# A change to a kernel

A Trainium2 kernel in raw Bass. Each change is traced through the code before it is run; then its result is given, and at the end why.

## The inputs

From the reference program:

~~~python
kernel_name = 'mk_gnn_resnorm_d4_gnn_r8_d339b7'
~~~

The reference program's inputs, by name, type and shape:

~~~text
x: float32 [6250, 128]
src: int32 [106250]
dst: int32 [106250]
edge_type_4: int32 [106250]
edge_weight1: float32 [106250, 1]
node_type_3: int32 [6250]
L0_gnn_W: float32 [128, 128]
L0_gnn_W_self: float32 [128, 128]
L0_gnn_a_in: float32 [4, 64]
L0_gnn_a_out: float32 [4, 64]
L0_gnn_bias: float32 [128]
L0_gnn_ln_gamma: float32 [128]
L0_gnn_ln_beta: float32 [128]
L1_gnn_W_in: float32 [3, 128, 128]
L1_gnn_b_in: float32 [3, 128]
L1_gnn_Wk: float32 [2, 3, 128, 128]
L1_gnn_bk: float32 [2, 3, 128]
L1_gnn_Wq: float32 [2, 3, 128, 128]
L1_gnn_bq: float32 [2, 3, 128]
L1_gnn_Wv: float32 [2, 3, 128, 128]
L1_gnn_bv: float32 [2, 3, 128]
L1_gnn_Wa: float32 [2, 3, 128, 128]
L1_gnn_ba: float32 [2, 3, 128]
L1_gnn_a_rel: float32 [2, 4, 4, 32, 32]
L1_gnn_m_rel: float32 [2, 4, 4, 32, 32]
L1_gnn_mu: float32 [2, 4, 4]
L1_gnn_skip: float32 [2, 3]
L2_gnn_W: float32 [128, 128]
L2_gnn_b: float32 [128]
L3_gnn_edge_w: float32 [1, 128]
L3_gnn_edge_b: float32 [128]
L3_gnn_w1: float32 [128, 128]
L3_gnn_b1: float32 [128]
L3_gnn_w2: float32 [128, 128]
L3_gnn_b2: float32 [128]
L3_gnn_res_w: float32 [128, 128]
L3_gnn_res_b: float32 [128]
L3_gnn_eps: float32 [1]
L3_gnn_gamma: float32 [128]
L3_gnn_beta: float32 [128]
~~~

## The kernel

This version passes the check below. Parts that the changes do not touch are left out, as marked.

~~~python
from contextlib import ExitStack
import concourse.bass as bass
from concourse import mybir
P = 128
N = 6250
E = 106250
D = 128
H = 4
HD = D // H
R = 4
T = 3
NB = -(-N // P)
NP = NB * P
EC = -(-E // (P * 16)) * 16
assert P * EC >= E
CH = 8
GT = 7
# ... lines 18 to 22 left out
LB = 4
# ... lines 24 to 28 left out
SJ = 16
SN = CK // SJ
QH = 8
# ... lines 32 to 37 stand in the diff
ACT = mybir.ActivationFunctionType
AX = mybir.AxisListType
F32 = mybir.dt.float32
# ... lines 41 to 55 left out
    def sb(self, name, shape, dt=F32):
        return self.ctx.enter_context(self.nc.sbuf_tensor(f"{self.tag}_{name}", shape, dt))
    def ps(self, name, shape, dt=F32):
        return self.ctx.enter_context(self.nc.psum_tensor(f"{self.tag}_{name}", shape, dt))
    def sem(self, name):
        self.sems.append(self.nc.alloc_semaphore(f"{self.tag}_{name}"))
        return self.sems[-1]
    def block(self):
        return self.ctx.enter_context(self.nc.Block())
class Passed:
    def __init__(self, pool, sem):
        self.pool, self.sem = pool, sem
    def __call__(self):
        self.pool.sem_inc(self.sem, 1)
class Chain:
    def __init__(self, eng, sem):
        self.eng, self.sem, self.n = eng, sem, 0
# ... lines 73 to 105 left out
def cols3(ap):
    return ap.rearrange("p (a b) -> p a b", b=1)
def load_inputs(nc, g, a):
    with Space(nc, "ld") as s:
        loaded, made, chain = s.sem("loaded"), s.sem("made"), s.sem("chain")
        keys = s.sb("keys", [P, 3, EC], I32)
        weights = s.sb("weights", [P, EC])
        types = s.sb("types", [P, NB], I32)
# ... lines 114 to 131 left out
        def _(sp):
            sp.wait_ge(chain, 3)
            for k, src in ((1, a.dst), (0, a.src), (2, a.edge_type)):
                sp.dma_start(keys[0:full, k, :], src[0:full * EC].rearrange("(p c) -> p c", c=EC)).then_inc(loaded, 16)
# ... lines 136 to 141 left out
            with nc.allow_non_contiguous_dma(reason="one word a node, once"):
                sp.dma_start(types[:, 0:NB - 1], a.node_type[0:(NB - 1) * P].rearrange("(n p) -> p n", p=P)).then_inc(loaded, 16)
# ... lines 144 to 239 left out
def count_keys(nc, g, k, tag):
    with Space(nc, tag) as s:
        low, high, counted = s.sem("low"), s.sem("high"), s.sem("counted")
# ... lines 243 to 267 left out
        def _(act):
            for n in (0, 1):
                act.wait_ge(across, n + 1)
                act.activation(lows[:, n, 0:even, :].rearrange("p q w -> p (q w)"), px[:, n, 0:even * P], ACT.Copy)
                act.activation(lows[0:EC - even * P, n, even, :], px[0:EC - even * P, n, even * P:(even + 1) * P],
                               ACT.Copy).then_inc(lows_ok, 1)
        @block.vector
        def _(v):
            v.memset(zero[:, :], 0.0).then_inc(zeroed, 1)
            for c in range(NCH):
                if c >= 2:
                    v.wait_ge(counted, c - 1)
                compare(v, olo[:, c % 2, :, :], g.iota_b[:, :], digit_chunk(g, k, c, 0)).then_inc(low, 1)
# ... lines 281 to 286 left out
        def _(pe):
            pe.wait_ge(zeroed, 1)
            pe.matmul(pc[:, 0:NB], zero[:, :], zero[:, 0:NB], start=True, stop=False, skip_group_check=True)
            for c in range(NCH):
                pe.wait_ge(low, c + 1)
# ... lines 292 to 321 left out
    with nc.allow_non_contiguous_dma(reason="one word a partition, once"):
        sp.dma_start(b.prev[:, :], slots[0:P * EC, :].rearrange("(p c) w -> p c w", p=P)[:, 0, k:k + 1]).then_inc(b.loaded, 16)
def table_part(v, link, g, b, k, pb, i):
    F, t, small, diag, bc = b.F, b.t, b.small, b.diag, b.bc
    own = b.rec[:, :, k]
# ... lines 327 to 343 left out
    elif i == 5:
        v.tensor_scalar(diag[:, 0, :], g.ident[:, :], small[:, 0:1], None, ALU.mult)
        v.tensor_scalar(diag[:, 1, :], g.ident[:, :], own[:, 0:1], None, ALU.mult)
        v.tensor_scalar(diag[:, 2, :], g.ident[:, :], own[:, EC - 1:EC], None, ALU.mult).then_inc(b.ruled, 1)
# ... lines 348 to 396 left out
def place_edges(nc, g, k, slots, tag, blank=(), count=None, project=None):
    with Space(nc, tag) as s:
# ... lines 399 to 404 left out
        cleared, zeroed, waited = s.sem("cleared"), s.sem("zeroed"), s.sem("waited")
        olo = s.sb("olo", [P, 2, CH, P], BF16)
        ohi = s.sb("ohi", [P, HB, CH, NB], BF16)
        low = s.sb("low", [P, LB, CH, P], BF16)
# ... lines 409 to 431 left out
        if project is not None:
# ... lines 433 to 435 left out
            x_zero, loaded, gathered, across, typed, masks_out = (s.sem(x) for x in (
                "x_zero", "loaded", "gathered", "across", "typed", "masks_out"))
            x_turned, x_copied, made, scored, evac, packed = (s.sem(x) for x in (
                "x_turned", "x_copied", "made", "scored", "evac", "packed"))
# ... lines 440 to 446 stand in the diff
            xs = s.sb("xs", [P, 2, GT, D])
            xt = s.sb("xt", [P, 2, P])
            ht = s.sb("ht", [P, 2, P])
            row = s.sb("row", [P, 2, W0])
            first = s.sb("first", [P, H])
            p1 = s.ps("p1", [P, 512])
# ... lines 453 to 456 left out
        def _(sp):
            sp.wait_ge(zeroed, 2 if blank else 1)
            sp.dma_start(slots[0:1, :], edge[:, :]).then_inc(cleared, 16)
            n = 1
            for dst, w, whole in blank:
                step = EC * 4 // w
                body = dst[0:P * EC, :].rearrange("(p c) w -> p c w", p=P)
                for c in range(0, EC if whole else 0, step):
                    z = min(step, EC - c)
                    sp.dma_start(body[:, c:c + z, :], zrow[:, 0:z * w].rearrange("p (c w) -> p c w", w=w)).then_inc(cleared, 16)
                    n += 1
                sp.dma_start(dst[P * EC:P * EC + 1, :], zrow[0:1, 0:w]).then_inc(cleared, 16)
                n += 1
                spare = dst[P * EC + 1:dst.shape[0], :].rearrange("(n p) w -> p n w", p=P)
                for c in range(0, spare.shape[1], step):
                    z = min(step, spare.shape[1] - c)
                    sp.dma_start(spare[:, c:c + z, :], zrow[:, 0:z * w].rearrange("p (c w) -> p c w", w=w)).then_inc(cleared, 16)
                    n += 1
            if project is not None:
# ... lines 476 to 491 left out
                with nc.allow_non_contiguous_dma(reason="attention vectors into a block diagonal, once"):
                    for v_, vec in enumerate((a.a_in, a.a_out)):
                        for h in range(H):
                            for half in (0, 1):
                                col = (half * 2 + v_) * H + h
# ... lines 497 to 510 stand in the diff
                sp.wait_ge(stored[0], 16 * (NB - NB // 2))
                sp.wait_ge(stored[1], 16 * (NB // 2))
            sp.wait_ge(cleared, 16 * n)
        @block.vector
        def _(v):
# ... lines 516 to 566 left out
            def pack(n):
                b = n % 2
                v.wait_ge(scored, n + 1)
                if n >= 2:
                    v.wait_ge(stored[b], n // 2 * 16)
# ... lines 572 to 574 left out
                v.tensor_copy(row[:, b, D:D + 2 * H], p2[:, P + 2 * D:P + 2 * D + 2 * H]).then_inc(packed, 1)
# ... lines 576 to 599 left out
        def _(pe):
# ... lines 601 to 634 left out
            def turn_x(n):
# ... lines 636 to 644 left out
                pe.transpose(p1[:, 0:P], xs[:, n // GT % 2, n % GT, :], g.ident[:, :]).then_inc(x_turned, 1)
            def project_x(n):
# ... lines 647 to 649 left out
                if n >= 1:
                    pe.wait_ge(packed, n)
# ... lines 652 to 660 left out
            if project is not None:
                pe.wait_ge(gathered, 1)
                for t in range(T):
                    o = pe.transpose(p1[0:NB, t * P:(t + 1) * P], tmc[:, t, :], g.ident[:, :])
                o.then_inc(across, 1)
            for c in range(-2, NCH + 1):
# ... lines 667 to 681 left out
                if project is not None:
# ... lines 683 to 689 left out
                    if c == TAB0 + 5:
                        pe.wait_ge(b_.ruled, 1)
                        pe.wait_ge(x_copied, c // 2 + 1)
                        pe.matmul(p1[:, 0:3 * P], g.ones[:, :], b_.diag[:, :, :].rearrange("p a b -> p (a b)"),
                                  start=True, stop=True).then_inc(b_.spread, 1)
        @block.scalar
# ... lines 696 to 702 stand in the diff
                    act.wait_ge(apart, c - LB + 1)
                act.dma_start(low[:, c % LB, :, :].rearrange("p c w -> p (c w)"),
                              g.low_rows[k][c * CH:(c + 1) * CH, :].rearrange("(o c) w -> o (c w)", o=1).to_broadcast([P, CH * P])
                              ).then_inc(row_ok[c % LB], 16)
            def turned_digits(c):
# ... lines 708 to 711 left out
                act.activation(f, low[:, c % LB, :, :], ACT.Square, bias=g.minus[:, 0:1]).then_inc(apart, 1)
# ... lines 713 to 715 left out
                act.activation(otb[:, c % 2, :, :], f, ACT.Relu, bias=1.0, scale=-1.0).then_inc(low_b, 1)
                act.wait_ge(low_b, c + 1)
                act.activation(f, f, ACT.Relu, bias=1.0, scale=-1.0).then_inc(low_f, 1)
            for c in range(LB - 1):
                load_row(c)
            for c in range(-3, NCH + 1):
# ... lines 722 to 725 left out
                if project is not None and c >= 0 and c // 2 < NB:
                    n = c // 2
                    if c % 2 == 0:
# ... lines 729 to 731 left out
                        act.activation(xt[:, n % 2, :], p1[:, 0:P], ACT.Copy).then_inc(x_copied, 1)
                    else:
                        act.wait_ge(made, n + 1)
                        act.activation(ht[:, n % 2, :], p2[:, 0:P], ACT.Copy).then_inc(evac, 1)
        @block.gpsimd
        def _(pool):
# ... lines 738 to 740 left out
            for c in range(NCH):
# ... lines 742 to 747 left out
                if project is not None and c % 2 == 1 and 0 <= (c - 5) // 2 < NB:
                    n = (c - 5) // 2
                    pool.wait_ge(packed, n + 1)
# ... lines 751 to 787 left out
def attention_sweep(nc, g, k, table, width, index, score, voff, array, out, tag):
    dots = score is None
    with Space(nc, tag) as s:
# ... lines 791 to 794 left out
        stored = [s.sem(f"stored{b}") for b in (0, 1)]
        first_ok, back, waited = s.sem("first_ok"), s.sem("back"), s.sem("waited")
        G = s.sb("G", [P, GR, CK, width])
# ... lines 798 to 818 left out
        W = AW[:, cell:cell + H * CK].rearrange("p (h c) -> p h c", h=H)
        QS = s.ps("QS", [P, QH, D])
        LB = s.ps("LB", [P, 512])
        L = LB[:, 0:H * (CK + 1)].rearrange("p (h c) -> p h c", h=H)
        pr, pt, pa = (AW[:, q * 512:(q + 1) * 512] for q in range(3))
        X = s.sb("X", [P, 2, H, HD + 1, CK + 1])
# ... lines 825 to 831 left out
        def _(pool):
# ... lines 833 to 843 left out
            for b in (0, 1):
                pool.wait_ge(stored[b], 16 * SN * (NCK // 2))
# ... lines 846 to 854 left out
        def _(sp):
# ... lines 856 to 866 left out
            for c in range(NCK):
# ... lines 868 to 870 left out
                for j in range(0, CK, SJ):
                    sp.dma_start(rows_out[:, c * CK + j:c * CK + j + SJ, :], ROW[:, c % 2, j:j + SJ, :]).then_inc(stored[c % 2], 16)
            for b in (0, 1):
                sp.wait_ge(stored[b], 16 * SN * (NCK // 2))
        @block.scalar
        def _(act):
            act.wait_ge(init, 1)
            def flags(c):
                if c >= 2:
                    act.wait_ge(shifted, c - 1)
                act.activation(FL[:, c % 2, :, 1:CK + 1],
                               g.FNEG[:, k, c * CK:(c + 1) * CK].rearrange("p (o c) -> p o c", o=1).to_broadcast([P, H, CK]),
                               ACT.Copy).then_inc(flagged, 1)
            def turn_values(c):
# ... lines 885 to 887 left out
                act.activation(VT[:, c % 2, :, :], G[:, c % GR, :, voff:voff + D].rearrange("p c w -> p w c"), ACT.Copy).then_inc(turned_v, 1)
            def powers(c):
# ... lines 890 to 896 left out
                act.activation(X[:, c % 2, :, HD, 1:CK + 1], DW[:, c % 2, :, 1:CK + 1], ACT.Exp).then_inc(powered, 1)
            def rows_of(c):
                act.wait_ge(summed, c + 1)
                if c >= 2:
                    act.wait_ge(stored[c % 2], 16 * SN * (c // 2))
                act.activation(ROW[:, c % 2, :, D + H:RO], M[:, c % 2, :, 1:CK + 1].rearrange("p h c -> p c h"), ACT.Copy)
                act.activation(ROW[:, c % 2, :, 0:D + H], X[:, c % 2, :, :, 1:CK + 1].rearrange("p h d c -> p c (h d)"),
                               ACT.Copy).then_inc(rowed, 1)
# ... lines 905 to 918 left out
        def _(v):
# ... lines 920 to 932 left out
            v.sem_inc(init, 1)
# ... lines 934 to 971 left out
            def fall(c):
                b = c % 2
                v.tensor_tensor(Z[:, b, :, 1:CK + 1], M[:, b, :, 0:CK], M[:, b, :, 1:CK + 1], ALU.subtract).then_inc(z_ok, 1)
# ... lines 975 to 1065 left out
            v.tensor_tensor(E[:, :, :], E[:, :, :], cols3(mc[:, 0, :]).to_broadcast([P, H, P]), ALU.subtract).then_inc(shrunk, 1)
# ... lines 1067 to 1085 left out
def plain_sweep(nc, g, a, table, weight, out, tag):
    w = D + 1 if weight else D
    k = 1
    with Space(nc, tag) as s:
# ... lines 1090 to 1092 left out
        stored = [s.sem(f"stored{b}") for b in (0, 1)]
        first_ok, back, waited = s.sem("first_ok"), s.sem("back"), s.sem("waited")
        G = s.sb("G", [P, GR, CK, D])
# ... lines 1096 to 1098 left out
        S = s.ps("S", [P, 2, CK, D])
# ... lines 1100 to 1108 left out
        def _(pool):
# ... lines 1110 to 1118 left out
            for b in (0, 1):
                pool.wait_ge(stored[b], 16 * SN * (NCK // 2))
# ... lines 1121 to 1129 left out
        def _(sp):
# ... lines 1131 to 1136 left out
            for c in range(NCK):
                sp.wait_ge(rowed, c + 1)
                for j in range(0, CK, SJ):
                    sp.dma_start(rows_out[:, c * CK + j:c * CK + j + SJ, :], ROW[:, c % 2, j:j + SJ, :]).then_inc(stored[c % 2], 16)
            for b in (0, 1):
                sp.wait_ge(stored[b], 16 * SN * (NCK // 2))
        @block.scalar
        def _(act):
            if weight:
                act.wait_ge(chain, 2)
            for c in range(NCK):
# ... lines 1148 to 1150 left out
                act.activation(ROW[:, c % 2, 0:CK - 1, 0:D], S[:, c % 2, 0:CK - 1, :], ACT.Copy).then_inc(rowed, 1)
        @block.vector
        def _(v):
# ... lines 1154 to 1157 left out
            def beside(c):
# ... lines 1159 to 1166 left out
                if 0 <= G < NB // GT:
                    cut = slice(G * GT, (G + 1) * GT)
                    wide = [P, GT, D]
                    line = vec[:, :].rearrange("p (o d) -> p o d", o=1).to_broadcast(wide)
# ... lines 1171 to 1174 left out
                    else:
                        own = g.OWN[:, cut, :]
                        link(v.tensor_tensor(own, own, cols3(g.DINV[:, cut]).to_broadcast(wide), ALU.mult))
                        link(v.tensor_tensor(own, own, line, ALU.add))
            for c in range(NCK):
# ... lines 1180 to 1182 left out
                if c >= 2:
                    v.wait_ge(rowed, c - 1)
                    v.wait_ge(stored[b], 16 * SN * (c // 2))
# ... lines 1186 to 1195 left out
                v.sem_inc(used, 1)
# ... lines 1197 to 1207 left out
class Wide:
# ... lines 1209 to 1213 left out
    def run(self, loads, body, stores=()):
        s = self.s
        block = s.block()
        stored = s.sem("stored")
# ... lines 1218 to 1233 left out
        def _(act):
# ... lines 1235 to 1237 left out
            if stores:
                act.wait_ge(self.chain, count["n"])
                for dst, src in stores:
                    act.dma_start(dst, src).then_inc(stored, 16)
                act.wait_ge(stored, 16 * len(stores))
def norm_rows(v, link, fn, buf, sq, st):
# ... lines 1244 to 1246 left out
    link(v.tensor_tensor(buf, buf, cols3(st[:, 0, :]).to_broadcast(full), ALU.add))
# ... lines 1248 to 1252 left out
    link(v.tensor_tensor(buf, buf, cols3(st[:, 2, :]).to_broadcast(full), ALU.mult))
def row_of(ap):
    return ap.rearrange("(o d) -> o d", o=1).to_broadcast([P, D])
def by_tile(row):
    return row.rearrange("p (o d) -> p o d", o=1).to_broadcast([P, NB, D])
def attention_mean(v, link, NV, eps, rec, dst):
    cell = NV[:, :, 0:D + H].rearrange("p n (h d) -> p n h d", h=H)
    link(v.tensor_scalar(rec, cell[:, :, :, HD], eps, None, ALU.add))
    link(v.reciprocal(rec, rec))
    for h in range(H):
        last = v.tensor_tensor(dst[:, :, h * HD:(h + 1) * HD], cell[:, :, h, 0:HD],
                               rec[:, :, h:h + 1].to_broadcast([P, NB, HD]), ALU.mult)
# ... lines 1265 to 1273 left out
def turn_layer(nc, g, a, sums, closes_l0, l, tables, tag):
    gcn = tables is None
    LAG = 11 if gcn else 3
    NG = NB // GT
    RING = 4 if gcn else NG
    with Space(nc, tag) as s:
        fetched = [s.sem(f"fetched{q}") for q in range(NG)]
        masks_ok = [s.sem(f"masks_ok{q}") for q in range(NG)]
        types_ok = [s.sem(f"types_ok{b}") for b in (0, 1)]
        w_ok, par_ok, rel_ok, cleared, scaled, chain, meaned, centered, squared, ready, rooted, ask, ans, normed = (
            s.sem(x) for x in ("w_ok", "par_ok", "rel_ok", "cleared", "scaled", "chain", "meaned", "centered", "squared", "ready",
                               "rooted", "ask", "ans", "normed"))
        turned_x, masked_x, made_h, h_kept, kept = (s.sem(x) for x in ("turned_x", "masked_x", "made_h", "h_kept", "kept"))
        NV = s.sb("NV", [P, RING * GT, RO])
# ... lines 1288 to 1297 stand in the diff
        if closes_l0:
            par = s.sb("par", [P, 3, D])
        else:
            AG = s.sb("AG", [P, 2, GT, D])
            sk = s.sb("sk", [P, T])
            gate = s.sb("gate", [P, 2, NB])
        if gcn:
# ... lines 1305 to 1309 left out
            pg = s.ps("pg", [P, 512])
            centered2, squared2, spread2, rooted2, normed2, turned2, copied2, made2, owned = (s.sem(x) for x in (
# ... lines 1312 to 1320 stand in the diff
            row = s.sb("row", [P, 2, R, 2 * D])
            first = s.sb("first", [P, D])
# ... lines 1323 to 1330 stand in the diff
        waited = s.sem("waited")
        block = s.block()
        wide = [P, GT, D]
        def group(G):
            return slice(G * GT, (G + 1) * GT)
        @block.gpsimd
        def _(pool):
            passed = Passed(pool, waited)
            for n in range(NB):
# ... lines 1340 to 1342 left out
                pool.indirect_dma_start(out=NV[:, n % (RING * GT), :], out_offset=None, in_=sums,
                                        in_offset=bass.IndirectOffsetOnAxis(ap=g.LASTI[:, 0 if closes_l0 else 1, n:n + 1], axis=0)
                                        ).then_inc(fetched[n // GT], 16)
            if not gcn:
                for n in range(NB):
                    pool.wait_ge(q_kept, n + 1)
# ... lines 1349 to 1363 left out
        def _(sp):
            def masks(G):
                cut = slice(G * GT * P, (G + 1) * GT * P)
                sp.dma_start(MR[:, :, cut], g.masks_b[:, cut].rearrange("(o t) n -> o t n", o=1).to_broadcast([P, T, GT * P])
                             ).then_inc(masks_ok[G], 16)
                if not closes_l0:
                    sp.dma_start(g.HH[:, group(G), :], rows(g.kept_h)[:, group(G), :]).then_inc(masks_ok[G], 16)
                if gcn:
                    sp.dma_start(g.X[:, group(G), :], rows(g.kept_x)[:, group(G), :]).then_inc(masks_ok[G], 16)
                if closes_l0:
                    if G < NG - 1:
                        sp.dma_start(g.X[:, group(G), :], rows_of(a.x, G * GT, GT)).then_inc(masks_ok[G], 16)
                    else:
                        sp.wait_ge(cleared, 1)
                        sp.dma_start(g.X[:, G * GT:NB - 1, :], rows_of(a.x, G * GT, GT - 1)).then_inc(masks_ok[G], 16)
                        sp.dma_start(g.X[0:N - (NB - 1) * P, NB - 1, :], a.x[(NB - 1) * P:N, :]).then_inc(masks_ok[G], 16)
# ... lines 1380 to 1386 stand in the diff
                sp.dma_start(par[:, 2, :], row_of(a.ln_beta)).then_inc(par_ok, 16)
                W, B = a.W_in, a.b_in
            else:
# ... lines 1390 to 1409 stand in the diff
                masks(G)
            for s_ in range(-3, NB + LAG):
                if s_ >= 0 and s_ % GT == 0 and 2 <= s_ // GT + 1 < NG:
                    types(s_ // GT + 1)
                G = (s_ + 3) // GT
                if closes_l0 and (s_ + 3) % GT == 0 and G < NG:
# ... lines 1416 to 1418 left out
                if not gcn and (s_ - 5) % GT == 0 and 0 <= G < NG:
                    sp.wait_ge(h_kept, (G + 1) * GT)
# ... lines 1421 to 1428 stand in the diff
                if gcn and 0 <= n < NB and n % GT == GT - 1:
                    sp.wait_ge(owned, n + 1)
                    sp.dma_start(rows(g.table2)[:, group(n // GT), :], g.OWN[:, group(n // GT), :]).then_inc(stored[0], 16)
            if gcn:
                sp.wait_ge(stored[0], 16 * NG)
            else:
                if not closes_l0:
# ... lines 1436 to 1438 left out
                sp.wait_ge(stored[0], 16 * (NB - NB // 2))
                sp.wait_ge(stored[1], 16 * (NB // 2))
# ... lines 1441 to 1450 stand in the diff
                v.sem_inc(ask, 1)
                v.wait_ge(ans, 1)
# ... lines 1453 to 1455 left out
                for t in range(1, T):
# ... lines 1457 to 1459 left out
            if gcn:
                link(v.tensor_scalar(g.DINV[:, :], g.CNT[:, 1, :], 1.0, None, ALU.add))
                v.sem_inc(ask, 1)
                v.wait_ge(ans, 2)
                link(v.reciprocal(g.DINV[:, :], g.DINV[:, :]))
            def mean(G, eps, dst):
# ... lines 1466 to 1468 left out
                link(v.tensor_scalar(rec[:, :, :], cell[:, :, :, HD], eps, None, ALU.add))
                link(v.reciprocal(rec[:, :, :], rec[:, :, :]))
                v.tensor_tensor(dst.rearrange("p n (h d) -> p n h d", h=H), cell[:, :, :, 0:HD],
                                rec[:, :, :].rearrange("p n (h o) -> p n h o", o=1).to_broadcast([P, GT, H, HD]),
                                ALU.mult).then_inc(meaned, 1)
                v.wait_ge(meaned, G + 1)
            def close_part(G, j):
# ... lines 1476 to 1487 left out
                elif j == 2:
                    v.tensor_tensor(hh, hh, cols3(st[:, 0, :]).to_broadcast(wide), ALU.add).then_inc(centered, 1)
# ... lines 1490 to 1493 left out
                elif j == 4:
                    v.wait_ge(rooted, 2 * G + 1)
                    link(v.reciprocal(st[:, 2, :], st[:, 2, :]))
                    link(v.tensor_tensor(hh, hh, cols3(st[:, 2, :]).to_broadcast(wide), ALU.mult))
                    link(v.tensor_tensor(hh, hh, flat(par[:, 1, :]), ALU.mult))
                    link(v.tensor_tensor(x, x, hh, ALU.add))
                elif j == 5:
                    link(v.tensor_reduce(st[:, 0, :], x, AX.X, ALU.add))
                    link(v.tensor_scalar(st[:, 0, :], st[:, 0, :], -1.0 / D, None, ALU.mult))
                    v.tensor_tensor(x, x, cols3(st[:, 0, :]).to_broadcast(wide), ALU.add).then_inc(centered, 1)
                else:
# ... lines 1505 to 1509 left out
                    v.tensor_tensor(x, x, cols3(st[:, 2, :]).to_broadcast(wide), ALU.mult).then_inc(normed, 1)
                    v.wait_ge(normed, G + 1)
            def gelu_part(G, j):
# ... lines 1513 to 1531 left out
                elif j == 5:
                    v.wait_ge(masks_ok[G], 48 if gcn else 32)
                    hh = g.HH[:, group(G), :]
                    link(v.tensor_tensor(hh, hh, cols3(gate[:, 1, group(G)]).to_broadcast(wide), ALU.mult))
            def front(q):
                if q < NB:
                    if closes_l0:
# ... lines 1539 to 1541 left out
            def mask_x(n):
                v.wait_ge(turned_x, n + 1)
                if n >= 2:
                    v.wait_ge(made_h, n - 1)
                v.tensor_tensor(xm[:, n % 2, :, :], px[:, 0:P].rearrange("p (o n) -> p o n", o=1).to_broadcast([P, T, P]),
                                MR[:, :, n * P:(n + 1) * P], ALU.mult).then_inc(masked_x, 1)
            def keep_h(n):
                v.wait_ge(made_h, n + 1)
                if closes_l0:
                    v.tensor_copy(g.HH[:, n, :], ph[:, 0:D]).then_inc(h_kept, 1)
                else:
                    v.scalar_tensor_tensor(out=g.HH[:, n, :], in0=ph[:, 0:D], scalar=gate[:, 0, n:n + 1], in1=g.HH[:, n, :],
                                           op0=ALU.mult, op1=ALU.add).then_inc(h_kept, 1)
            def mask_h(n):
                v.wait_ge(turned_h, n + 1)
                if n >= 2:
# ... lines 1558 to 1569 stand in the diff
                    v.wait_ge(h_kept, (G + 1) * GT)
                    link(v.tensor_tensor(x, x, g.HH[:, group(G), :], ALU.add))
                    link(v.tensor_reduce(s2[:, 0, :], x, AX.X, ALU.add))
                    link(v.tensor_scalar(s2[:, 0, :], s2[:, 0, :], -1.0 / D, None, ALU.mult))
                    v.tensor_tensor(x, x, cols3(s2[:, 0, :]).to_broadcast(wide), ALU.add).then_inc(centered2, 1)
# ... lines 1575 to 1578 left out
                elif j == 2:
                    v.wait_ge(rooted2, G + 1)
                    link(v.reciprocal(s2[:, 2, :], s2[:, 2, :]))
                    v.tensor_tensor(x, x, cols3(s2[:, 2, :]).to_broadcast(wide), ALU.mult).then_inc(normed2, 1)
# ... lines 1583 to 1585 left out
                v.tensor_scalar(g.OWN[:, n, :], pg[:, 0:D], g.DINV[:, n:n + 1], None, ALU.mult).then_inc(owned, 1)
            for q in range(GT):
                front(q)
# ... lines 1589 to 1596 stand in the diff
                if 0 <= s_ + 2 < NB:
                    keep_h(s_ + 2)
# ... lines 1599 to 1606 stand in the diff
                    if 0 <= s_ - 5 < NB:
                        norm_part((s_ - 5) // GT, (s_ - 5) % GT)
                front(s_ + 3 + GT)
        @block.scalar
        def _(act):
            if not closes_l0:
                act.wait_ge(ask, 1)
                act.activation(sk[:, :], sk[:, :], ACT.Exp).then_inc(ans, 1)
            if gcn:
# ... lines 1616 to 1622 left out
            def front(q):
# ... lines 1624 to 1626 left out
                if closes_l0:
# ... lines 1628 to 1641 left out
                    elif j == 1:
                        act.wait_ge(ready, G + 1)
                        act.activation(SQ[:, G % 2, :, :], SQ[:, G % 2, :, :], ACT.Exp).then_inc(rooted, 1)
# ... lines 1645 to 1662 stand in the diff
                    act.wait_ge(made2, n - 1)
                act.activation(xt[:, n % 2, :], pf[:, 0:P], ACT.Copy).then_inc(copied2, 1)
            def norm_part(G, j):
# ... lines 1666 to 1672 left out
                front(q)
            for s_ in range(-3, NB + LAG):
                if not gcn:
# ... lines 1676 to 1682 stand in the diff
                    if 0 <= s_ - 5 < NB:
                        norm_part((s_ - 5) // GT, (s_ - 5) % GT)
# ... lines 1685 to 1691 stand in the diff
                    pe.wait_ge(normed, G + 1)
                if n >= 1:
                    pe.wait_ge(masked_x, n)
                src = g.X[:, n, :] if closes_l0 else AG[:, G % 2, n % GT, :]
                pe.transpose(px[:, 0:P], src, g.ident[:, :]).then_inc(turned_x, 1)
# ... lines 1697 to 1709 stand in the diff
                    pe.wait_ge(masked_h, n)
                pe.transpose(pT[:, 0:P], g.HH[:, n, :], g.ident[:, :]).then_inc(turned_h, 1)
            def make_kvq(n):
                G, q = n // GT, (n % GT) * P
                types = MT[:, G % 2, q:q + P]
                pe.wait_ge(masked_h, n + 1)
                if n >= 1:
                    pe.wait_ge(kv_kept, n)
                    pe.wait_ge(q_kept, n)
                for m in (0, 1):
# ... lines 1720 to 1739 stand in the diff
                if n >= 1:
                    pe.wait_ge(copied2, n)
# ... lines 1742 to 1747 left out
            for s_ in range(-3, NB + LAG):
# ... lines 1749 to 1752 left out
                if not gcn:
                    if 0 <= s_ + 1 < NB:
                        turn_h(s_ + 1)
                    if s_ == 0:
                        pe.wait_ge(rel_ok, 16 * 15)
                        pe.wait_ge(scaled, 1)
# ... lines 1759 to 1762 left out
                else:
                    if s_ == 8:
                        pe.wait_ge(rel_ok, 16)
# ... lines 1766 to 1769 left out
def turn_plain(nc, g, a, sums, table, NV, tag):
    NG = NB // GT
    with Space(nc, tag) as s:
# ... lines 1773 to 1775 left out
        turned, copied, made, kept, stored = (s.sem(x) for x in ("turned", "copied", "made", "kept", "stored"))
# ... lines 1777 to 1794 left out
        def _(sp):
# ... lines 1796 to 1798 left out
            for G in range(NG):
                sp.wait_ge(normed, G + 1)
                sp.dma_start(rows(table)[:, group(G), :], g.X[:, group(G), :]).then_inc(stored, 16)
            sp.wait_ge(stored, 16 * NG)
        @block.vector
        def _(v):
            link = Chain(v, chain)
            def first(G):
# ... lines 1807 to 1815 left out
                v.tensor_tensor(x, x, cols3(m[:, 0, :]).to_broadcast(wide), ALU.add).then_inc(centered, 1)
            def second(G):
# ... lines 1818 to 1823 left out
                v.tensor_tensor(x, x, cols3(m[:, 2, :]).to_broadcast(wide), ALU.mult).then_inc(normed, 1)
# ... lines 1825 to 1832 left out
        def _(act):
            def copy(n):
# ... lines 1835 to 1837 left out
                act.activation(xt[:, n % 2, :], pt[:, n % 2, 0:P], ACT.Copy).then_inc(copied, 1)
            def keep(n):
                act.wait_ge(made, n + 1)
                act.activation(g.RES[:, n, :], pb[:, n % 2, 0:D], ACT.Copy).then_inc(kept, 1)
# ... lines 1842 to 1878 left out
def close_all(nc, g, a, sums, NV, out, tag):
    NG = NB // GT
    with Space(nc, tag) as s:
# ... lines 1882 to 1884 left out
        parted, squared, varied, ready, rooted, centered, squared2, spread, rooted2, normed, stored = (s.sem(x) for x in (
# ... lines 1886 to 1891 left out
        b1 = s.sb("b1", [P, 1])
# ... lines 1893 to 1920 left out
        def _(sp):
# ... lines 1922 to 1925 left out
            for G in range(NG):
                sp.wait_ge(normed, G + 1)
                if G < NG - 1:
                    sp.dma_start(rows_of(out, G * GT, GT), g.X[:, group(G), :]).then_inc(stored, 16)
                else:
                    sp.dma_start(rows_of(out, G * GT, GT - 1), g.X[:, G * GT:NB - 1, :]).then_inc(stored, 16)
                    sp.dma_start(out[(NB - 1) * P:N, :], g.X[0:N - (NB - 1) * P, NB - 1, :]).then_inc(stored, 16)
            sp.wait_ge(stored, 16 * (NG + 1))
        @block.vector
        def _(v):
# ... lines 1936 to 1964 left out
            for G in range(NG):
                v.tensor_tensor(HH[:, group(G), :], HH[:, group(G), :], flat(stat[:, 0, :]), ALU.subtract).then_inc(parted, 1)
# ... lines 1967 to 1971 left out
            def first(G):
# ... lines 1973 to 1980 left out
                v.tensor_tensor(x, x, cols3(m[:, 0, :]).to_broadcast(wide), ALU.add).then_inc(centered, 1)
            def second(G):
# ... lines 1983 to 1988 left out
                v.tensor_tensor(x, x, cols3(m[:, 2, :]).to_broadcast(wide), ALU.mult).then_inc(normed, 1)
# ... lines 1990 to 1995 left out
        def _(act):
            act.wait_ge(loaded, 96)
            for s_ in range(-3, NB):
                n = s_ + 3
                if n < NB:
# ... lines 2001 to 2003 left out
                    act.activation(xt[:, n % 2, :], pt[:, n % 2, 0:P], ACT.Copy).then_inc(copied, 1)
                n = s_ + 2
                if 0 <= n < NB:
# ... lines 2007 to 2009 left out
                    act.activation(zt[:, n % 2, :], pz[:, n % 2, 0:P], ACT.Relu, bias=b1[:, 0:1]).then_inc(bent, 1)
# ... lines 2011 to 2074 left out
def gnn_kernel(nc, a, out):
    g = Args()
    with ExitStack() as ctx:
        def sb(name, shape, dt=F32):
            return ctx.enter_context(nc.sbuf_tensor(name, shape, dt))
        def dram(name, shape, dt=F32):
            return nc.dram_tensor(name, shape, dt, kind="Internal").ap()
# ... lines 2082 to 2086 left out
        g.TM = sb("TM", [P, NB, T])
# ... lines 2088 to 2102 left out
        PAD = P * EC + 1 + NP
        slots = [dram(f"slots{k}", (1 + P * EC, RW)) for k in (0, 1)]
        starts = [dram(f"starts{k}", (PAD, H)) for k in (0, 1)]
        queries = g.queries = dram("queries", (PAD, D))
        sums0 = dram("sums0", (P * EC + 1 + P, RO))
        sums2 = dram("sums2", (P * EC + 1 + P, D))
# ... lines 2109 to 2115 stand in the diff
        table2 = g.table2 = dram("table2", (NP, D))
        table3 = dram("table3", (NP, D))
        with nc.sbuf_tensor("HH0", [P, NB, D], F32) as g.HH:
            with nc.sbuf_tensor("NS", [P, NB, 2 * H], F32) as g.NS:
                with ExitStack() as sort:
# ... lines 2121 to 2128 left out
                    g.head = sbs("head", [P, 1])
                    g.idle = sbs("idle", [P, 1])
                    g.START = sbs("START", [P, 2, NB])
                    with ExitStack() as inputs:
# ... lines 2133 to 2135 left out
                        g.low_rows = [dram(f"low_rows{k}", (EC, P), BF16) for k in (0, 1)]
# ... lines 2137 to 2162 left out
        g.X = sb("X", [P, NB, D])
# ... lines 2164 to 2203 left out
~~~

## The check

Each version is built for the chip and then run in the instruction-level simulator with its race detector on. The run must end, and the outputs must be finite and agree with the reference within bounds. A version can fail by a data race, a semaphore race, a deadlock, NaN or inf, wrong values, a read of memory that it has not written, or a refusal by the build. The simulator fills memory that was never written with NaN and refuses most reads of bytes that still belong to an earlier tile. The race detector takes semaphore waits and drains, with what follows from them, as order. Queue order serves between TensorE's matmuls and transposes, except in the row-tile case below; on another engine it does not order a compute instruction's write after an earlier compute instruction's read, whatever the distance. It also counts as data races, when nothing orders them, two engines on one PSUM bank and 32-partition quadrant, reads included; two matmuls from different row tiles of one tiling mode into one bank and quadrant; and two Pool instructions in which different Q7 cores both read or both write the same 16 partitions, the cores being counted from each operand's start partition. A wait on an engine's compute instruction covers its earlier compute instructions. Most reads of SBUF or PSUM bytes last written under another tensor's name are refused, padding included.

## Change 1, to the kernel above

~~~diff
--- before.py
+++ after.py
@@ -32,6 +32,7 @@
 QB = 3
 BIG = 1.0e30
 RW = 4
+PART = 32
 W0 = D + 2 * H
 RO = H * (HD + 1) + H
 ALU = mybir.AluOpType
@@ -440,7 +441,6 @@
             stored = [s.sem(f"stored{b}") for b in (0, 1)]
             put, taken, back = s.sem("put"), s.sem("taken"), s.sem("back")
             tmc = s.sb("tmc", [P, T, NB])
-            tf = s.sb("tf", [NB, T, P])
             tb = s.sb("tb", [NB, T, P], BF16)
             W = s.sb("W", [P, 2, D])
             A = s.sb("A", [P, 4 * H])
@@ -497,14 +497,13 @@
                                 sp.dma_start(A[h * HD:(h + 1) * HD, col:col + 1],
                                              vec[h:h + 1, half * HD:(half + 1) * HD].rearrange("o d -> d o")).then_inc(loaded, 16)
                 sp.wait_ge(typed, 1)
-                sp.dma_start(g.masks_f.rearrange("t (n p) -> n t p", p=P), tf[:, :, :]).then_inc(masks_out, 16)
                 sp.dma_start(g.masks_b.rearrange("t (n p) -> n t p", p=P), tb[:, :, :]).then_inc(masks_out, 16)
                 for n_ in range(NB):
                     if n_ % GT == 0 and n_ + GT < NB:
                         tiles(n_ // GT + 1)
                     sp.wait_ge(packed, n_ + 1)
                     sp.dma_start(table[n_ * P:(n_ + 1) * P, :], row[:, n_ % 2, :]).then_inc(stored[n_ % 2], 16)
-                sp.wait_ge(masks_out, 32)
+                sp.wait_ge(masks_out, 16)
                 sp.wait_ge(b_.loaded, 32)
                 sp.wait_ge(x_ok[0], 16 * (NB // GT // 2 + 2))
                 sp.wait_ge(x_ok[1], 16 * (NB // GT // 2))
@@ -696,7 +695,6 @@
         def _(act):
             if project is not None:
                 act.wait_ge(across, 1)
-                act.activation(tf[:, :, :].rearrange("p t n -> p (t n)"), p1[0:NB, 0:T * P], ACT.Copy)
                 act.activation(tb[:, :, :].rearrange("p t n -> p (t n)"), p1[0:NB, 0:T * P], ACT.Copy).then_inc(typed, 1)
             def load_row(c):
                 if c >= LB:
@@ -1288,10 +1286,13 @@
         rec = s.sb("rec", [P, GT, H])
         SQ = s.sb("SQ", [P, 2, GT, D])
         MR = s.sb("MR", [P, T, NP], BF16)
-        MT = s.sb("MT", [T, 2, GT * P])
+        MT = s.sb("MT", [PART * 3, 2, GT * P], BF16)
         st = s.sb("st", [P, 3, GT])
         w1 = s.sb("w1", [P, T, D])
-        b1 = s.sb("b1", [T, D])
+        lines = 1 if gcn else 4
+        bias = s.sb("bias", [PART * 3, lines, D])
+        bp = s.sb("bp", [PART * 3, lines, D], BF16)
+        bias_ok, bias_set = s.sem("bias_ok"), s.sem("bias_set")
         xm = s.sb("xm", [P, 2, T, P])
         px = s.ps("px", [P, 512])
         ph = s.ps("ph", [P, 512])
@@ -1312,9 +1313,8 @@
                 "centered2", "squared2", "spread2", "rooted2", "normed2", "turned2", "copied2", "made2", "owned"))
         else:
             w3 = s.sb("w3", [P, 3, T, D])
-            b3 = s.sb("b3", [T, 3, D])
-            bd = s.sb("bd", [P, 2, R, D])
-            mu = s.sb("mu", [P, R * H])
+            bd = s.sb("bd", [P, 2, R, HD])
+            mu = s.sb("mu", [P, R])
             xh = s.sb("xh", [P, 2, T, P])
             kv = s.sb("kv", [P, 2, 2, P])
             qr = s.sb("qr", [P, 4, D])
@@ -1323,8 +1323,8 @@
             pT = s.ps("pT", [P, 512])
             pq = s.ps("pq", [P, 512])
             pk = s.ps("pk", [P, 4, 512])
-            turned_h, masked_h, made_kvq, kv_kept, q_kept, related, packed_k, packed_v = (s.sem(x) for x in (
-                "turned_h", "masked_h", "made_kvq", "kv_kept", "q_kept", "related", "packed_k", "packed_v"))
+            turned_h, masked_h, made_kvq, kv_kept, q_kept, related, packed = (s.sem(x) for x in (
+                "turned_h", "masked_h", "made_kvq", "kv_kept", "q_kept", "related", "packed"))
             put = [s.sem(f"put{r}") for r in range(4)]
             taken, back = s.sem("taken"), s.sem("back")
         stored = [s.sem(f"stored{b}") for b in (0, 1)]
@@ -1380,7 +1380,9 @@
             def types(G):
                 if G >= 2:
                     sp.wait_ge(made_h if gcn else made_kvq, (G - 1) * GT)
-                sp.dma_start(MT[:, G % 2, :], g.masks_f[:, G * GT * P:(G + 1) * GT * P]).then_inc(types_ok[G % 2], 16)
+                for i in range(3):
+                    sp.dma_start(MT[i * PART:i * PART + T, G % 2, :], g.masks_b[:, G * GT * P:(G + 1) * GT * P]
+                                 ).then_inc(types_ok[G % 2], 16)
             if closes_l0:
                 sp.dma_start(par[:, 0, :], row_of(a.bias)).then_inc(par_ok, 16)
                 sp.dma_start(par[:, 1, :], row_of(a.ln_gamma)).then_inc(par_ok, 16)
@@ -1390,20 +1392,24 @@
                 sp.dma_start(sk[:, :], a.skip[l].rearrange("(o t) -> o t", o=1).to_broadcast([P, T])).then_inc(par_ok, 16)
                 W, B = a.Wa[l], a.ba[l]
             sp.dma_start(w1[:, :, :], W.rearrange("t i o -> i t o")).then_inc(w_ok, 16)
-            sp.dma_start(b1[:, :], B).then_inc(w_ok, 16)
+            sp.wait_ge(cleared, 1)
+            for i in range(3):
+                for m, line in enumerate((B,) if gcn else (B, a.bk[tables], a.bv[tables], a.bq[tables])):
+                    sp.dma_start(bias[i * PART:i * PART + T, m, :], line).then_inc(bias_ok, 16)
             masks(0)
             types(0)
             if gcn:
                 sp.dma_start(W2[:, :], a.W2).then_inc(rel_ok, 16)
             else:
-                for m, (Wm, Bm) in enumerate(((a.Wk, a.bk), (a.Wv, a.bv), (a.Wq, a.bq))):
+                for m, Wm in enumerate((a.Wk, a.Wv, a.Wq)):
                     sp.dma_start(w3[:, m, :, :], Wm[tables].rearrange("t i o -> i t o")).then_inc(rel_ok, 16)
-                    sp.dma_start(b3[:, m, :], Bm[tables]).then_inc(rel_ok, 16)
-                sp.dma_start(mu[:, :], a.mu[tables].rearrange("(o r) h -> o (r h)", o=1).to_broadcast([P, R * H])).then_inc(rel_ok, 16)
-                sp.wait_ge(cleared, 1)
+                with nc.allow_non_contiguous_dma(reason="a word for each head and relation, once"):
+                    for h in range(H):
+                        sp.dma_start(mu[h * HD:(h + 1) * HD, :],
+                                     a.mu[tables][:, h:h + 1].rearrange("r o -> o r").to_broadcast([HD, R])).then_inc(rel_ok, 16)
                 for m, rel in enumerate((a.a_rel, a.m_rel)):
                     for h in range(H):
-                        sp.dma_start(bd[h * HD:(h + 1) * HD, m, :, h * HD:(h + 1) * HD],
+                        sp.dma_start(bd[h * HD:(h + 1) * HD, m, :, :],
                                      rel[tables, :, h].rearrange("r d e -> d r e")).then_inc(rel_ok, 16)
             types(1)
             for G in range(1, NG):
@@ -1421,8 +1427,7 @@
                     sp.dma_start(rows(g.kept_h)[:, group(G), :], g.HH[:, group(G), :]).then_inc(kept, 16)
                 n = s_ - 2
                 if not gcn and 0 <= n < NB:
-                    sp.wait_ge(packed_k, n + 1)
-                    sp.wait_ge(packed_v, n + 1)
+                    sp.wait_ge(packed, n + 1)
                     sp.dma_start(g.table1[n * P:(n + 1) * P, :, :].rearrange("p r w -> p (r w)"),
                                  row[:, n % 2, :, :].rearrange("p r w -> p (r w)")).then_inc(stored[n % 2], 16)
                 n = s_ - 11
@@ -1441,10 +1446,18 @@
         @block.vector
         def _(v):
             link = Chain(v, chain)
-            if not gcn:
-                if closes_l0:
-                    v.memset(g.X[:, NB - 1, :], 0.0)
-                v.memset(bd[:, :, :, :], 0.0).then_inc(cleared, 1)
+            if closes_l0:
+                v.memset(g.X[:, NB - 1, :], 0.0)
+            v.memset(MT[:, :, :], 0.0)
+            v.memset(bias[:, :, :], 0.0).then_inc(cleared, 1)
+            v.wait_ge(bias_ok, 48 * lines)
+            link(v.tensor_copy(bp[:, :, :], bias[:, :, :]))
+            for part in (1, 2):
+                for q in range(part, 3):
+                    low = slice(q * PART, (q + 1) * PART)
+                    link(v.tensor_tensor(bias[low, :, :], bias[low, :, :], bp[low, :, :], ALU.subtract))
+                    link(v.tensor_copy(bp[low, :, :], bias[low, :, :]))
+            v.sem_inc(bias_set, 1)
             v.wait_ge(par_ok, 48 if closes_l0 else 16)
             if not closes_l0:
                 link(v.tensor_scalar(sk[:, :], sk[:, :], -1.0, None, ALU.mult))
@@ -1558,12 +1571,6 @@
                     v.wait_ge(made_kvq, n - 1)
                 v.tensor_tensor(xh[:, n % 2, :, :], pT[:, 0:P].rearrange("p (o n) -> p o n", o=1).to_broadcast([P, T, P]),
                                 MR[:, :, n * P:(n + 1) * P], ALU.mult).then_inc(masked_h, 1)
-            def pack_keys(n):
-                b = n % 2
-                v.wait_ge(related, n + 1)
-                if n >= 2:
-                    v.wait_ge(stored[b], 16 * (n // 2))
-                v.tensor_copy(row[:, b, :, 0:D], pk[:, 2 * b, :].rearrange("p (r w) -> p r w", r=R)).then_inc(packed_k, 1)
             def norm_part(G, j):
                 x = g.X[:, group(G), :]
                 if j == 0:
@@ -1589,8 +1596,7 @@
             if not gcn:
                 v.wait_ge(rel_ok, 16 * 15)
                 link(v.tensor_scalar(mu[:, :], mu[:, :], float(HD) ** -0.5, None, ALU.mult))
-                keys = bd[:, 0, :, :].rearrange("p r (h e) -> p (r h) e", h=H)
-                v.tensor_tensor(keys, keys, cols3(mu[:, :]).to_broadcast([P, R * H, HD]), ALU.mult).then_inc(scaled, 1)
+                v.tensor_tensor(bd[:, 0, :, :], bd[:, 0, :, :], cols3(mu[:, :]).to_broadcast([P, R, HD]), ALU.mult).then_inc(scaled, 1)
             for s_ in range(-3, NB + LAG):
                 if s_ + 3 < NB:
                     mask_x(s_ + 3)
@@ -1599,8 +1605,6 @@
                 if not gcn:
                     if 0 <= s_ + 1 < NB:
                         mask_h(s_ + 1)
-                    if 0 <= s_ - 2 < NB:
-                        pack_keys(s_ - 2)
                 else:
                     if 0 <= s_ - 10 < NB:
                         own_rows(s_ - 10)
@@ -1645,18 +1649,20 @@
             def keep_kvq(n):
                 act.wait_ge(made_kvq, n + 1)
                 if n >= 2:
-                    act.wait_ge(related, n - 1)
+                    act.wait_ge(related, 2 * H * (n - 1))
                 act.activation(kv[:, n % 2, :, :].rearrange("p m n -> p (m n)"), pq[:, 0:2 * P], ACT.Copy).then_inc(kv_kept, 1)
                 if n >= 4:
                     act.wait_ge(put[n % 4], 16 * (n // 4))
                 act.activation(qr[:, n % 4, :], pq[:, 2 * P:2 * P + D], ACT.Copy).then_inc(q_kept, 1)
-            def pack_values(n):
+            def pack_rows(n):
                 b = n % 2
-                act.wait_ge(related, n + 1)
+                act.wait_ge(related, 2 * H * (n + 1))
                 if n >= 2:
                     act.wait_ge(stored[b], 16 * (n // 2))
-                act.activation(row[:, b, :, D:2 * D], pk[:, 2 * b + 1, :].rearrange("p (r w) -> p r w", r=R),
-                               ACT.Copy).then_inc(packed_v, 1)
+                for m in (0, 1):
+                    o = act.activation(row[:, b, :, m * D:(m + 1) * D].rearrange("p r (h e) -> p r h e", h=H),
+                                       pk[:, :, m * P:(m + 1) * P].rearrange("p h (r e) -> p r h e", r=R), ACT.Copy)
+                o.then_inc(packed, 1)
             def copy_x(n):
                 act.wait_ge(turned2, n + 1)
                 if n >= 2:
@@ -1676,7 +1682,7 @@
                     if 0 <= s_ < NB:
                         keep_kvq(s_)
                     if 0 <= s_ - 2 < NB:
-                        pack_values(s_ - 2)
+                        pack_rows(s_ - 2)
                 else:
                     if 0 <= s_ - 8 < NB:
                         copy_x(s_ - 8)
@@ -1685,7 +1691,8 @@
                 front(s_ + 3 + GT)
         @block.tensor
         def _(pe):
-            pe.wait_ge(w_ok, 32)
+            pe.wait_ge(w_ok, 16)
+            pe.wait_ge(bias_set, 1)
             def turn_x(n):
                 G = n // GT
                 if n % GT == 0:
@@ -1697,13 +1704,13 @@
             def make_h(n):
                 G, q = n // GT, (n % GT) * P
                 if n % GT == 0:
-                    pe.wait_ge(types_ok[G % 2], 16 * (G // 2 + 1))
+                    pe.wait_ge(types_ok[G % 2], 48 * (G // 2 + 1))
                 pe.wait_ge(masked_x, n + 1)
                 if n >= 1:
                     pe.wait_ge(h_kept, n)
                 for t in range(T):
                     pe.matmul(ph[:, 0:D], xm[:, n % 2, t, :], w1[:, t, :], start=(t == 0), stop=False)
-                pe.matmul(ph[:, 0:D], MT[:, G % 2, q:q + P], b1[:, :], start=False, stop=True).then_inc(made_h, 1)
+                pe.matmul(ph[:, 0:D], MT[:, G % 2, q:q + P], bp[:, 0, :], start=False, stop=True).then_inc(made_h, 1)
             def turn_h(n):
                 pe.wait_ge(h_kept, n + 1)
                 if n >= 1:
@@ -1720,20 +1727,22 @@
                     o = pq[:, m * P:(m + 1) * P]
                     for t in range(T):
                         pe.matmul(o, w3[:, m, t, :], xh[:, n % 2, t, :], start=(t == 0), stop=False)
-                    pe.matmul(o, b3[:, m, :], types, start=False, stop=True)
+                    pe.matmul(o, bp[:, 1 + m, :], types, start=False, stop=True)
                 o = pq[:, 2 * P:2 * P + D]
                 for t in range(T):
                     pe.matmul(o, xh[:, n % 2, t, :], w3[:, 2, t, :], start=(t == 0), stop=False)
-                pe.matmul(o, types, b3[:, 2, :], start=False, stop=True).then_inc(made_kvq, 1)
+                pe.matmul(o, types, bp[:, 3, :], start=False, stop=True).then_inc(made_kvq, 1)
             def relate(n):
                 b = n % 2
                 pe.wait_ge(kv_kept, n + 1)
-                if n >= 2:
-                    pe.wait_ge(packed_k, n - 1)
-                    pe.wait_ge(packed_v, n - 1)
-                pe.matmul(pk[:, 2 * b, :], kv[:, b, 0, :], bd[:, 0, :, :].rearrange("p r d -> p (r d)"), start=True, stop=True)
-                pe.matmul(pk[:, 2 * b + 1, :], kv[:, b, 1, :], bd[:, 1, :, :].rearrange("p r d -> p (r d)"),
-                          start=True, stop=True).then_inc(related, 1)
+                if n >= 1:
+                    pe.wait_ge(packed, n)
+                for m in (0, 1):
+                    for h in range(H):
+                        own = slice(h * HD, (h + 1) * HD)
+                        o = pe.matmul(pk[:, h, m * P:(m + 1) * P], kv[own, b, m, :],
+                                      bd[own, m, :, :].rearrange("p r e -> p (r e)"), start=True, stop=True)
+                        o.then_inc(related, 1)
             def turn_next(n):
                 if n % GT == 0:
                     pe.wait_ge(normed2, n // GT + 1)
@@ -2109,7 +2118,6 @@
         sums3 = dram("sums3", (P * EC + 1 + P, D + 1))
         g.kept_x = dram("kept_x", (NP, D))
         g.kept_h = dram("kept_h", (NP, D))
-        g.masks_f = dram("masks_f", (T, NP))
         g.masks_b = dram("masks_b", (T, NP), BF16)
         table0 = dram("table0", (NP, W0))
         table1 = g.table1 = dram("table1", (NP, R, 2 * D))
~~~

### Trace

1. The diff, in order.
- `PART = 32` is added.
- `tf`, its DMA and its ACT copy go; `masks_out` drops from 32 to 16; `g.masks_f` is dropped.
- `MT` becomes bf16 [96, 2, 896]; `b1` and `b3` become `bias` (fp32) and `bp` (bf16), [96, lines, 128], with `bias_ok` and `bias_set`.
- `bd` shrinks to [P, 2, R, 32] and `mu` to [P, R].
- `packed_k` and `packed_v` become `packed`.
- `types` issues three DMAs per group; bias and mu loads change, and `cleared` is awaited earlier.
- Vector memsets `MT` and `bias` and splits the bias; `pack_keys` goes.
- ACT `pack_rows` reads all four `pk` banks; `related` counts 8 a tile.
- PE takes K=96 bias matmuls and, in `relate`, eight K=32 matmuls.

2. Masks. SP waits `typed`, which rides on the ACT copy into `tb`, then issues one DMA on `masks_out`: 16, matching `sp.wait_ge(masks_out, 16)`. `masks_b` is bf16 (T, NP), and `MT` is bf16, so the new loads do not cast, which a DMA issued from SP could not do. No printed line still reads `tf` or `masks_f`; the rest is left out.

3. Is every row of the 96-row operands written before PE reads it? Vector runs `v.memset(MT...)` and then `v.memset(bias...).then_inc(cleared, 1)`, both over 96 partitions. SP waits `cleared` 1 before the bias DMAs and before `types(0)`, and a wait on the second memset covers the first. DMAs fill rows 0-2, 32-34 and 64-66; the others stay zero. `bp` is written whole by `tensor_copy(bp, bias)`. Rows 3-31 contribute 0 times 0.

4. Bias counts. Non-gcn: 3 × 4 = 12 DMAs, 192 = 48 × 4. Gcn: 3 DMAs, 48 = 48 × 1. SP needs only `cleared`, which vector raises before waiting on `bias_ok`, so there is no cycle. In a gcn layer `cleared` is now raised as well, since the memsets stand outside any condition.

5. Does the split give the right value? First, `bp` holds bf16(b) in all three parts. Part 1: quadrants 1 and 2 subtract, leaving r1 = b - bf16(b), and `bp` there is bf16(r1). Part 2: quadrant 2 subtracts again and keeps bf16(r2). Each part is multiplied by the same 0/1 mask, so PSUM sums about 24 bits of b in fp32. `low` gives partitions 32:64 and 64:96 for both inputs, so both start in one quadrant. Each step goes through `link`, as the dependent in-place steps elsewhere do; `Chain`'s body is left out. `bias_set` follows the chain, and PE waits for it first.

6. `MT` ring. `types_ok[b]` gains 48 per group; group 0 needs 48, group 2 needs 96, in line with `48 * (G // 2 + 1)`. For G=2, SP waits `made_kvq` 7 (or `made_h` 7), so group 0's readers are done and its 48 was consumed before group 2 adds any. No early completions are mixed.

7. K=96 matmuls. Operands are both bf16 and start at partition 0; output is fp32 PSUM in the group that the fp32 matmuls opened with `start=(t == 0)`. Their K=128 tile and the K=96 tile both begin at row 0. `bp` lines are B, bk, bv, bq; `1 + m` gives k and v, and 3 gives q. The w3 order is k, v, q, which matches.

8. `rel_ok`. Three w3, four mu and eight bd loads make 15, so 16·15 holds in vector and PE; gcn's W2 gives 16. The bd loads cover four 32-partition bands × two m × four r × 32 e, hence all of it, and the removed zeroing is not needed. `mu[h*HD:(h+1)*HD, r]` = mu[r, h], broadcast over e, so the key scaling is unchanged.

9. `relate` and row tiles. Head h uses partitions 32h..32h+31 of `kv` and `bd`, so row tile h, writing `pk[:, h, m*128:(m+1)*128]`: bank h only. Could different row tiles meet in one bank? No: the bank index equals h. The m=1 matmul clears bank h's bits, but the Trainium skill's PSUM page states that `first_mm` clears bits, not data, and m=0 accumulates no further. Starts 0, 32, 64, 96 are legal tile positions. PSUM is px, ph, pT, pq plus four pk banks: 8.

10. `related` values. Eight increments per tile. `pack_rows(0)` waits 8, n=1 waits 16, the last (n=48) waits 392 = 8 × 49. `keep_kvq(2)` waits 8, so relate(0) has finished reading `kv[:, 0]`.

11. `pack_rows`. Input `p h (r e) -> p r h e` is strides 32, 512, 1 with counts 4, 4, 32; output is [P, 4, 4, 32]. Three free dims are in the range that other activations here use. Column order (h e) inside each r equals the old block-diagonal result. Keys land at 0:128, values at 128:256. The last activation raises `packed`, and that covers the m=0 one. `row[b]` reuse is held by `stored[b]` 16·(n//2).

12. Single-buffered `pk`: PE's `pe.wait_ge(packed, n)` for n ≥ 1 keeps relate(n) behind the read of tile n-1, so no bank is shared between ACT and PE. Vector no longer touches `pk`.

13. Can that tighter wait hang? On ACT, `pack_rows(n-1)` runs in trip n+1 after `keep_kvq(n+1)`, which needs make_kvq(n+1) on PE. So PE must issue make_kvq(n+1) before relate(n). The PE calls are in lines left out; four lines fit two guarded calls, but their order is not printed. If make_kvq(s_) precedes relate(s_-1), trip 1 goes make_kvq(1), relate(0); trip 2 goes make_kvq(2), relate(1) waiting `packed` 1, which ACT gives after keep_kvq(2), itself needing `related` 8 from relate(0). It runs. At the end, ACT trip 49 skips keep_kvq and packs 47, so relate(48) proceeds. The printed lines show no cycle.

14. SP stores at `n = s_ - 2` after `packed` n+1, the same count the pair of semaphores carried. SP's `types` wait at trip (G-1)·GT needs `made_kvq` of that many tiles, the previous PE trip. Space: MT falls from 7168 to 3584 bytes, bd from 4096 to 1024, while bias and bp take 3072 against 2048 before.

15. Weighing. Step 3 closes uninitialised reads, step 9 bank conflicts, step 10 reuse of `kv`, steps 5 and 11 values. The riskiest new access is the eight row-tiled matmuls into the now single-buffered `pk`, closed by bank index h and `pe.wait_ge(packed, n)`. The remaining doubt is the unseen PE order of step 13. The forecast is that the version passes.

Verdict before the run: it passes the check (chance of passing: 80 in 100).

### Result

The version passed the check. It also gave the right result on a Trainium2 chip.

## Why change 1 passed

A near version failed with a data race:

~~~text
PsumBankConflict: PSUM bank conflict (core 0): Activation READ(t0_pk) and the earlier DVE READ(t0_pk) both use PSUM bank 4, partitions 0-31, and nothing orders them: the earlier instruction is DVE instruction #3878 and engine Activation is only synchronized with DVE instructions through #3870.
Prior Instruction I-35213 : DVE TensorCopy wait:S[t0_related]>=8 out=[dt.float32@t0_row_set:[[2048, 128], [256, 4], [1, 128]]] in=[dt.float32@t0_pk_set:[[2048, 128], [32, 4], [512, 4], [1, 32]]]  update:S[t0_packed_k]++1
[cut]
~~~

From that version to this one (the hunks that bear on the fault; 4 others are left out):

~~~diff
--- before.py
+++ after.py
@@ -1573,11 +1572,4 @@
                 v.tensor_tensor(xh[:, n % 2, :, :], pT[:, 0:P].rearrange("p (o n) -> p o n", o=1).to_broadcast([P, T, P]),
                                 MR[:, :, n * P:(n + 1) * P], ALU.mult).then_inc(masked_h, 1)
-            def pack_keys(n):
-                b = n % 2
-                v.wait_ge(related, 2 * H * (n + 1))
-                if n >= 2:
-                    v.wait_ge(stored[b], 16 * (n // 2))
-                v.tensor_copy(row[:, b, :, 0:D].rearrange("p r (h e) -> p r h e", h=H),
-                              pk[:, :, 0:P].rearrange("p h (r e) -> p r h e", r=R)).then_inc(packed_k, 1)
             def norm_part(G, j):
                 x = g.X[:, group(G), :]
@@ -1665,12 +1655,13 @@
                     act.wait_ge(put[n % 4], 16 * (n // 4))
                 act.activation(qr[:, n % 4, :], pq[:, 2 * P:2 * P + D], ACT.Copy).then_inc(q_kept, 1)
-            def pack_values(n):
+            def pack_rows(n):
                 b = n % 2
                 act.wait_ge(related, 2 * H * (n + 1))
                 if n >= 2:
                     act.wait_ge(stored[b], 16 * (n // 2))
-                act.activation(row[:, b, :, D:2 * D].rearrange("p r (h e) -> p r h e", h=H),
-                               pk[:, :, P:2 * P].rearrange("p h (r e) -> p r h e", r=R),
-                               ACT.Copy).then_inc(packed_v, 1)
+                for m in (0, 1):
+                    o = act.activation(row[:, b, :, m * D:(m + 1) * D].rearrange("p r (h e) -> p r h e", h=H),
+                                       pk[:, :, m * P:(m + 1) * P].rearrange("p h (r e) -> p r h e", r=R), ACT.Copy)
+                o.then_inc(packed, 1)
             def copy_x(n):
                 act.wait_ge(turned2, n + 1)
@@ -1746,6 +1737,5 @@
                 pe.wait_ge(kv_kept, n + 1)
                 if n >= 1:
-                    pe.wait_ge(packed_k, n)
-                    pe.wait_ge(packed_v, n)
+                    pe.wait_ge(packed, n)
                 for m in (0, 1):
                     for h in range(H):
~~~

The new `relate` puts head h in bank `pk[:, h, ...]` and uses columns 0:128 for keys and 128:256 for values, so every one of the four banks holds both. The weak spot is who empties them. Here both copies are in `pack_rows`, on ACT, so no second engine reads these banks; `pe.wait_ge(packed, n)` keeps the next tile's matmuls out of the banks until the second copy is done.

In the near version `pack_keys` on DVE read `pk[:, :, 0:P]` and `pack_values` on ACT read `pk[:, :, P:2 * P]`. Both waited for `related` and, from the third tile on, for `stored[b]`; neither wait orders the two reads of one tile. The message reports this: the earlier read is a DVE TensorCopy waiting for `t0_related` >= 8, updating `t0_packed_k`, and ACT was synchronized with DVE only through #3870, not #3878. Its Activation partner is cut off; likely `pack_values`. Bank 4 fits `pk[:, 0, :]`, after px, ph, pT and pq.

The deciding rule is in the message, and the Trainium skill's PSUM page agrees: two engines on one bank and quadrant collide, reads against reads included, even at disjoint columns. The kernel before the change also read on two engines, but keys sat in bank `2 * b` and values in `2 * b + 1`. The near version on a chip: not run.

The trace in hindsight. The forecast was right. Step 12 decided it, with "Vector no longer touches `pk`", though it argued only ACT against PE and did not name the ACT and DVE read pair that failed in the near version. Step 11 has no support in the printed code for "in the range that other activations here use": the printed activations elsewhere have at most two free dims, and three appear only in vector instructions such as the one in `mean`; the passing build settles that ACT takes three. Step 13 rested on left-out PE calls; the pass settles that this order does not hang.

To carry over. When a change re-lays matmul output so that each PSUM bank holds parts that two engines used to copy out of separate banks, check that the copies are ordered against each other, reads included, and not only against the matmuls.
